# A change to a kernel

A Trainium2 kernel in raw Bass. Each change is traced through the code before it is run; then its result is given, and at the end why.

## The inputs

The reference program's inputs, by name, type and shape:

~~~text
L0_attn_hidden_states: float32 [8, 512, 128]
L0_attn_Wq: float32 [128, 128]
L0_attn_bq: float32 [128]
L0_attn_Wk: float32 [128, 128]
L0_attn_bk: float32 [128]
L0_attn_Wv: float32 [128, 128]
L0_attn_bv: float32 [128]
L0_attn_Wo: float32 [384, 128]
L0_attn_bo: float32 [128]
L0_attn_Wg: float32 [128, 3]
L0_attn_bg: float32 [3]
L0_attn_Wc: float32 [512, 128]
L0_attn_bc: float32 [128]
L0_attn_Ws: float32 [128, 1]
L0_attn_bs: float32 [1]
L0_ffn_Wq: float32 [1024, 128]
L0_ffn_keys: float32 [8, 32, 2, 64]
L0_ffn_W_down: float32 [8192, 128]
L0_ffn_W_up: float32 [8192, 128]
~~~

## The kernel

This version passes the check below. Parts that the changes do not touch are left out, as marked.

~~~python
from contextlib import ExitStack
import concourse.bass as bass
from concourse import mybir
from concourse.alu_op_type import AluOpType as ALU
F32 = mybir.dt.float32
BF16 = mybir.dt.bfloat16
ACT = mybir.ActivationFunctionType
AX_X = mybir.AxisListType.X
P = 128
RATIO = 4
SELECT_K = 64
WINDOW = 32
# ... lines 13 to 15 left out
HEADS = 8
# ... lines 17 to 19 left out
VECS = 2 * HEADS
SLOTS = 22
PAIRS = [(5, 0), (6, 0), (7, 0), (0, 7), (0, 6), (0, 5), (0, 4), (0, 3), (0, 2), (0, 1), (2, 0),
# ... lines 23 to 26 left out
CANDS = len(PAIRS)
THIRDS = CANDS - 1 - 2 * SLOTS
TWO = 2 * CANDS
# ... lines 30 to 32 left out
for slot in range(SLOTS):
    held = PAIRS[slot:CANDS - 1:SLOTS]
# ... lines 35 to 54 left out
HALF_H = HEADS // 2
def program(nc, x, wq, bq, wk, bk, wv, bv, wo, bo, wg, bg, wc, bc, ws, bs,
            ffn_wq, ffn_keys, ffn_down, ffn_up, out):
    B, L, D = x.shape
    assert D == P and L % P == 0 and B % 2 == 0
    TB = L // P
    TILES = B * TB
# ... lines 62 to 66 left out
    LAST = 2
    SCALE = float((D // N_HEADS) ** -0.5)
    HK = HEADS * KEYS
    assert TB == 4 and BLOCKS == P and TB * WKEYS + CS <= 512 and 2 * HK <= 512
    ctx = ExitStack()
    with ctx:
# ... lines 73 to 105 left out
        fwq_sb = sb("fwq_sb", [P, HEADS, D])
        keys_sb = sb("keys_sb", [P, 2, P])
        keysT = sb("keysT", [P, HEADS, 2, KEYS])
# ... lines 109 to 114 left out
        rank_sum = sb("rank_sum", [P, HALF_H, CANDS])
        rank_first = sb("rank_first", [P, HALF_H])
        gaps_of = sb("gaps_of", [P, HALF_H, CANDS])
# ... lines 118 to 176 left out
        gap = [sb(f"gap{i}", [P, HEADS, CANDS]) for i in range(4)]
        slot_gap = sb("slot_gap", [P, HEADS, SLOTS])
        last8 = [sb(f"last8_{i}", [P, HEADS, 8]) for i in range(2)]
        past = sb("past", [P, HEADS, CANDS])
        side = sb("side", [P, HEADS, CANDS], BF16)
        sideT = sb("sideT", [P, L], BF16)
        squareT = sb("squareT", [P, L], BF16)
        out_by = sb("out_by", [P, HEADS, CANDS])
        drop = sb("drop", [P, HEADS, CANDS])
        den = [sb(f"den{i}", [P, HEADS]) for i in range(2)]
        rden = [sb(f"rden{i}", [P, HEADS]) for i in range(2)]
        prob = [sb(f"prob{i}", [P, HEADS, CANDS]) for i in range(2)]
        wgt = [sb(f"wgt{i}", [P, HEADS, CANDS]) for i in range(2)]
        wgt4 = sb("wgt4", [P, HEADS // 2, CANDS])
        wgt2 = [sb(f"wgt2_{i}", [P, 2, CANDS]) for i in range(2)]
        last_drop = sb("last_drop", [P, HEADS, CANDS])
        last_y = sb("last_y", [P, TB, D])
# ... lines 194 to 197 left out
        tanh_f = sb("tanh_f", [P, TB, D])
        tanh1_f = sb("tanh1_f", [P, TB, D])
        half_f = sb("half_f", [P, TB, D])
        y1 = sb("y1", [P, TB, D])
        y3 = sb("y3", [P, TB, D])
# ... lines 203 to 227 left out
        out_by_done, drop_done, prob_done, sum_done, rden_done = (
            sem(n) for n in ("out_by_done", "drop_done", "prob_done", "sum_done", "rden_done"))
        half_out = sem("half_out")
        wgt_done, wgt4_done, wgt2_done, c_ready, c_out = (
            sem(n) for n in ("wgt_done", "wgt4_done", "wgt2_done", "c_ready", "c_out"))
        last_past, last_square, last_kept, last_wgt = (
            sem(n) for n in ("last_past", "last_square", "last_kept", "last_wgt"))
        late_act, last_act, last_norm, last_step, last_done = (
            sem(n) for n in ("late_act", "last_act", "last_norm", "last_step", "last_done"))
        last_moments = [sem("last_moments0"), sem("last_moments1")]
        act_done, f_ready, tanh_done, f_out = sem("act_done"), sem("f_ready"), sem("tanh_done"), sem("f_out")
# ... lines 239 to 248 left out
        y_step, y_free, y_done, y_stored = sem("y_step"), sem("y_free"), sem("y_done"), sem("y_stored")
# ... lines 250 to 272 left out
        def _(sp):
# ... lines 274 to 280 left out
            for k, src in enumerate([bs[0:1], bg[0:1], bg[1:2], bg[2:3]]):
                sp.dma_start(bz_sb[k * B:(k + 1) * B, :],
                             src.rearrange("(a n) -> a n", a=1).to_broadcast([B, 1])).then_inc(zw_in, 16)
# ... lines 284 to 300 left out
            def store_y(b):
                sp.wait_ge(y_done, b + 1)
# ... lines 303 to 309 left out
            for k in range(TB // LAST):
                sp.wait_ge(last_done, k + 1)
                sp.dma_start(out_v[:, bass.ds(TILES - TB + LAST * k, LAST), :], last_y[:, bass.ts(k, LAST), :]
                             ).then_inc(y_stored, 16)
            sp.wait_ge(y_stored, 16 * (B - 1 + TB // LAST))
        @block.gpsimd
        def _(pool):
# ... lines 317 to 344 left out
            def place_constants():
# ... lines 346 to 350 left out
                nc.gpsimd.memset(unit_col[:, TWO:TWO + 1], (CANDS / 2 - TOPK) / (OWN - CANDS / 2))
                nc.gpsimd.tensor_copy(unit_col[:, 0:TWO], ident[:, 0:TWO])
                nc.gpsimd.tensor_scalar(part_neg[:, :, :], part_id[:, :, 0:TWO], -1.0, None, ALU.mult)
                nc.gpsimd.tensor_scalar(own_block[:, :], ident[:, 0:TWO], OWN, None, ALU.mult)
                place(2, nc.gpsimd.memset(neg_block[:, :], -0.5))
                nc.gpsimd.affine_select(out=neg_block[:, 0:CANDS], in_=neg_block[:, 0:CANDS], compare_op=ALU.is_ge,
                                        fill=0.0, base=CANDS - 1, pattern=[[0, CANDS]], channel_multiplier=-1)
                place(3, nc.gpsimd.affine_select(out=neg_block[:, CANDS:TWO], in_=neg_block[:, CANDS:TWO],
                                                 compare_op=ALU.is_ge, fill=0.0, base=-CANDS, pattern=[[0, CANDS]],
                                                 channel_multiplier=1))
                place(PLACES, nc.gpsimd.tensor_tensor(own_block[:, :], own_block[:, :], neg_block[:, :], ALU.add))
            for g, (b0, b1) in enumerate(NORM_GROUPS):
# ... lines 363 to 368 left out
                nc.gpsimd.tensor_tensor(prod1[:, t], mv1[:, t, 0], rstd1[:, t], ALU.mult).then_inc(pool_step, 1)
                pool.wait_ge(pool_step, 3 * g + 3)
                nc.gpsimd.tensor_scalar(nmr1[:, t], prod1[:, t], -1.0, None, ALU.mult).then_inc(norm1_ready, 1)
                pool.wait_ge(norm1_ready, g + 1)
                for b in range(b0, b1):
                    if b in POOL_NORMS:
                        for t in range(TB * b, TB * b + TB):
                            last = nc.gpsimd.tensor_scalar(xn_all[:, t, :], x_sb[:, t, :], rstd1[:, t:t + 1],
                                                           nmr1[:, t:t + 1], ALU.mult, ALU.add)
# ... lines 378 to 380 left out
            def order_constants():
                nc.gpsimd.memset(ones16[:, :], 1.0)
                nc.gpsimd.tensor_scalar(half_diag[:, :], ident[:, :], 0.5, None, ALU.mult)
# ... lines 384 to 389 left out
            def past_of(n):
# ... lines 391 to 393 left out
                nc.gpsimd.tensor_tensor(past[:, :, :], gap[n % 4][:, :, :],
                                        last8[n % 2][:, :, 7:8].to_broadcast([P, HEADS, CANDS]),
                                        ALU.subtract).then_inc(past_done, 1)
            def count_matrix():
                pool.wait_ge(ahead_done, 1)
                nc.gpsimd.tensor_tensor(count_q32[0:TWO, :], ahead[0:TWO, :], neg_block[0:TWO, :], ALU.mult)
                nc.gpsimd.tensor_tensor(count_q[0:TWO, :], ahead[0:TWO, :], neg_block[0:TWO, :],
                                        ALU.mult).then_inc(count_q_done, 1)
            def square_of(n):
# ... lines 403 to 405 left out
                nc.gpsimd.tensor_tensor(squareT[0:TWO, :], sideT[0:TWO, :], sideT[0:TWO, :], ALU.mult).then_inc(square_done, 1)
            def drop_of(n):
                pool.wait_ge(out_by_done, n + 1)
                if n >= 1:
                    pool.wait_ge(prob_done, n)
                nc.gpsimd.tensor_tensor(drop[:, :, :], gap[n % 4][:, :, :], out_by[:, :, :],
                                        ALU.add).then_inc(drop_done, 1)
            def weigh(n):
                pool.wait_ge(rden_done, n + 1)
                w = wgt[n % 2]
                nc.gpsimd.tensor_tensor(w[:, :, :], prob[n % 2][:, :, :],
                                        rden[n % 2][:, :].unsqueeze(2).to_broadcast([P, HEADS, CANDS]),
                                        ALU.mult).then_inc(wgt_done, 1)
            def add_halves(n):
                pool.wait_ge(wgt_done, n + 1)
                w = wgt[n % 2]
                nc.gpsimd.tensor_tensor(wgt4[:, :, :], w[:, 0:HEADS // 2, :], w[:, HEADS // 2:HEADS, :],
# ... lines 423 to 429 left out
            def gelu_times_weights(b):
                pool.wait_ge(c_out, b + 1)
                if b >= 1:
                    pool.wait_ge(f_ready, b)
                nc.gpsimd.tensor_tensor(actT[:, :], geluT[:, bass.ts(b, L)], c_sb[:, :],
                                        ALU.mult).then_inc(act_done, 1)
# ... lines 436 to 446 left out
            def normalise_gates():
                pool.wait_ge(gate_inv, 1)
                nc.gpsimd.tensor_tensor(gates[:, :, :, :].rearrange("p g t b -> p g (t b)"), gsig[:, :, :],
                                        gnorm[:, :].unsqueeze(1).to_broadcast([P, 3, TILES]),
                                        ALU.mult).then_inc(gate_step, 1)
                pool.wait_ge(gate_step, 5)
            def scale_probs(b):
                pool.wait_ge(rinv_done, b + 1)
                nc.gpsimd.tensor_tensor(rgate[:, 0:TB], rinv[:, 0:TB],
                                        gates[:, WIN, :, bass.ds(b, 1)].rearrange("p t a -> p (t a)"), ALU.mult)
                nc.gpsimd.tensor_tensor(rgate[:, TB:TB + 2], rinv[:, TB:TB + 2],
                                        gates[:, COMP:SEL + 1, 0, bass.ds(b, 1)].rearrange("p g a -> p (g a)"),
                                        ALU.mult).then_inc(rgate_done, 1)
                pool.wait_ge(rgate_done, b + 1)
                nc.gpsimd.tensor_tensor(p_win[:, :, :], p_win[:, :, :],
                                        rgate[:, 0:TB].unsqueeze(2).to_broadcast([P, TB, WKEYS]), ALU.mult)
                nc.gpsimd.tensor_tensor(p_cs[:, 0:BLOCKS], p_cs[:, 0:BLOCKS],
                                        rgate[:, TB:TB + 1].to_broadcast([P, BLOCKS]), ALU.mult)
                nc.gpsimd.tensor_tensor(p_cs[0:SELECT_K, BLOCKS:CS], p_cs[0:SELECT_K, BLOCKS:CS],
                                        rgate[0:SELECT_K, TB + 1:TB + 2].to_broadcast([SELECT_K, SELECT_K]),
                                        ALU.mult).then_inc(p_scaled, 1)
            def norm2(b):
                pool.wait_ge(squares2, b + 1)
                nc.gpsimd.tensor_scalar(var2[:, :], sq2[:, :], 1.0 / D, 4e-6, ALU.mult, ALU.add).then_inc(norm2_step, 1)
                pool.wait_ge(norm2_step, b + 1)
                nc.gpsimd.tensor_tensor(rstd2[:, :], var2[:, :], neg_half[:, 0:TB], ALU.pow).then_inc(norm2_ready, 1)
            def gate_silu(b):
                pool.wait_ge(f_out, b + 1)
                if b >= 1:
                    pool.wait_ge(y_step, 2 * b)
                nc.gpsimd.tensor_tensor(y1[:, :, :], tanh1_f[:, :, :], half_f[:, :, :], ALU.mult).then_inc(y_step, 1)
            def gate_attention(b):
                pool.wait_ge(y_step, 2 * b + 1)
                pool.wait_ge(s_done, b + 1)
                if b >= 1:
                    pool.wait_ge(y_done, b)
                nc.gpsimd.tensor_tensor(y3[:, :, :], y1[:, :, :], s_norm[b % 2][:, :, :],
                                        ALU.mult).then_inc(y_step, 1)
            def add_input(b):
                pool.wait_ge(y_step, 2 * b + 2)
                pool.wait_ge(y_free, b + 1)
                nc.gpsimd.tensor_tensor(y_sb[:, :, :], y3[:, :, :], x_sb[:, bass.ts(b, TB), :],
                                        ALU.add).then_inc(y_done, 1)
            def turn(n):
# ... lines 491 to 513 left out
                    drop_of(n - 3)
                    add_halves(n - 4)
                    add_quarters(n - 4)
                    square_of(n - 2)
                    norm2(b - 1)
                else:
                    past_of(n - 2)
                    if b >= 2:
                        gate_attention(b - 2)
                    weigh(n - 4)
                    drop_of(n - 3)
                    add_halves(n - 4)
                    square_of(n - 2)
                    add_quarters(n - 4)
                    if b >= 2:
                        add_input(b - 2)
            count_matrix()
            order_constants()
            past_of(0)
            past_of(1)
            square_of(0)
            add_one()
            drop_of(0)
            square_of(1)
            sum_gates()
            normalise_gates()
            for n in range(TB, TILES):
                turn(n)
            past_of(TILES - 2)
            drop_of(TILES - 3)
            weigh(TILES - 4)
            square_of(TILES - 2)
            scale_probs(B - 1)
            add_halves(TILES - 4)
            add_quarters(TILES - 4)
            drop_of(TILES - 2)
# ... lines 550 to 555 stand in the diff
                t = slice(LAST * k, LAST * k + LAST)
                pool.wait_ge(last_moments[k], 2)
# ... lines 558 to 567 stand in the diff
            for half in range(2):
                act.dma_start(fwq_sb[half * DKEY:(half + 1) * DKEY, :, :],
                              ffn_wq[bass.ts(half, HEADS * DKEY), :].rearrange("(h c) d -> c h d", h=HEADS)
                              ).then_inc(fwq_in, 16)
            def norm_rows(b):
                act.wait_ge(norm1_ready, 1 + [b0 <= b < b1 for b0, b1 in NORM_GROUPS].index(True))
                for t in range(TB * b, TB * b + TB):
                    last = nc.scalar.activation(xn_all[:, t, :], x_sb[:, t, :], ACT.Identity,
                                                bias=nmr1[:, t:t + 1], scale=rstd1[:, t:t + 1])
                last.then_inc(xn_done[b % 2], 1)
            act.wait_ge(consts, CONSTS)
            for at, length, i, j, di, dj in pair_runs(HALF_V):
                chosen = bass.AP(ident, (i * TOPK + j) % P, [[P, P], [0, 2], [di * TOPK + dj, length]])
                last = nc.scalar.activation(
                    expert_of[:, i // HALF_V, :].rearrange("p (k c) -> p k c", k=2)[:, :, at:at + length],
                    chosen, ACT.Copy)
            last.then_inc(expert_of_done, 1)
            def side_of(n):
                if n < TILES - 1:
                    act.wait_ge(past_done, n + 1)
                else:
                    act.wait_ge(last_past, 1)
                if n >= 1:
                    act.wait_ge(sideT_ready, n)
                nc.scalar.activation(side[:, :, :], past[:, :, :], ACT.Sign).then_inc(side_done, 1)
            def out_by_of(n):
                act.wait_ge(count_ready, n + 1)
                if n >= 1:
                    act.wait_ge(drop_done, n)
                nc.scalar.activation(out_by[:, :, :].rearrange("p h c -> p (h c)"), f_bank[:, 0:HEADS * CANDS], ACT.Relu,
                                     scale=OUT_SCALE).then_inc(out_by_done, 1)
            def take_sides(n):
                act.wait_ge(sideT_ready, n + 1)
                if n >= 1:
                    act.wait_ge(count_ready, n)
                src = f_bank if n < TILES - 1 else t_bank
                nc.scalar.activation(sideT[0:TWO, :], src[0:TWO, :], ACT.Copy).then_inc(sideT_out, 1)
            def take_topT(n):
                act.wait_ge(topT_ready, n + 1)
                nc.scalar.activation(topT[:, :], t_bank[:, 0:2 * P], ACT.Copy).then_inc(topT_out, 1)
            def take_gaps(n):
                act.wait_ge(gap_ready, n + 1)
                if n >= 4:
                    act.wait_ge(drop_done, n - 3)
                nc.scalar.activation(gap[n % 4][:, :, :].rearrange("p h c -> p (h c)"), t_bank[:, 0:HEADS * CANDS],
                                     ACT.Copy).then_inc(gap_out, 1)
# ... lines 614 to 628 left out
            for b in range(B):
                act.wait_ge(xt_full, b + 1)
                nc.scalar.activation(xT_all[:, bass.ts(b, L)], scratch[b % 2][:, :], ACT.Copy).then_inc(xt_out, 1)
                if b == 0:
                    act.wait_ge(consts, 3)
                    act.wait_ge(zw_in, 16 * ZW_DMAS)
                    for r in range(B):
                        last = nc.scalar.activation(zw_rows[:, r, :, r], zw_sb[:, :], ACT.Copy)
                    last.then_inc(zw_done, 1)
                if b == 3:
                    act.wait_ge(w_late, 16 * LATE_DMAS)
                    centre_outputs()
                if b == 4:
                    act.wait_ge(experts_ready, 1)
                    nc.scalar.activation(downT[:, :], c_bank[:, 0:TWO], ACT.Copy)
                    nc.scalar.activation(up_sb[:, :], c_bank[0:TWO, 2 * P:3 * P], ACT.Copy).then_inc(experts_in, 1)
                    nc.scalar.activation(ahead[0:TWO, :], c_bank[0:TWO, P:P + TWO], ACT.Sign,
                                         bias=half_col[0:TWO, 0:1]).then_inc(ahead_done, 1)
                    take_topT(0)
                if b + 2 in ACT_NORMS:
                    norm_rows(b + 2)
                if b == 5:
                    take_gaps(0)
            act.wait_ge(z_ready, 1)
            nc.scalar.activation(z_sb[:, :], z_bank[0:4 * B, :], ACT.Identity, bias=bz_sb[:, 0:1]).then_inc(z_done, 1)
            take_topT(1)
            side_of(0)
            take_gaps(1)
            act.wait_ge(count_full, 1)
            nc.scalar.activation(count_s[0:TWO + 1, :], c_bank[0:TWO + 1, P:P + TWO], ACT.Copy).then_inc(count_in, 1)
            for b in range(B):
                act.wait_ge(side_full, b + 1)
                nc.scalar.activation(geluT[:, bass.ts(b, L)], side_bank[b % 2][0:TWO, :],
                                     ACT.Gelu).then_inc(side_out, 1)
            act.wait_ge(w_late, 16 * LATE_DMAS)
            nc.scalar.activation(bqs_sb[:, :], bq_sb[:, :], ACT.Copy, scale=SCALE).then_inc(bqs_done, 1)
            act.wait_ge(bqs_done, 1)
            act.wait_ge(gate_ready, 1)
# ... lines 667 to 673 stand in the diff
                    act.wait_ge(wgt_done, n - 1)
                    act.wait_ge(rden_done, n - 1)
# ... lines 676 to 685 stand in the diff
                    src = scratch[m_unit(b, k) % 2][0:dst.shape[0], cols:cols + dst.shape[1]]
                    if bias is None:
                        last = nc.scalar.activation(dst, src, ACT.Copy)
                    else:
                        last = nc.scalar.activation(dst, src, ACT.Identity, bias=bias[:, 0:1], scale=scale)
                last.then_inc(unit_out, 1)
            def row_squares(b):
                act.wait_ge(out_ready, b + 1)
                for j in range(TB):
                    last = nc.scalar.activation(spare[:, j, :], out_bank[:, bass.ts(j, D)], ACT.Square,
                                                accum_out=sq2[:, j:j + 1])
                last.then_inc(squares2, 1)
            def norm_attention(b):
                act.wait_ge(norm2_ready, b + 1)
                if b >= 2:
                    act.wait_ge(y_step, 2 * (b - 2) + 2)
                for j in range(TB):
                    last = nc.scalar.activation(s_norm[b % 2][:, j, :], out_bank[:, bass.ts(j, D)], ACT.Copy,
                                                scale=rstd2[:, j:j + 1])
                last.then_inc(s_done, 1)
            def weights_out(b):
                act.wait_ge(c_ready, TB * b + TB)
                if b >= 1:
                    act.wait_ge(act_done, b)
                nc.scalar.activation(c_sb[:, :], c_bank[0:TWO, :], ACT.Copy).then_inc(c_out, 1)
            def silu_parts(b):
                act.wait_ge(f_ready, b + 1)
                if b >= 1:
                    act.wait_ge(y_step, 2 * b - 1)
                f_v = (e_bank if b < B - 2 else last_f)[:, :].rearrange("p (t d) -> p t d", t=TB)
                nc.scalar.activation(tanh_f[:, :, :], f_v, ACT.Tanh, scale=0.5).then_inc(tanh_done, 1)
                nc.scalar.activation(half_f[:, :, :], f_v, ACT.Copy, scale=0.5)
                act.wait_ge(tanh_done, b + 1)
                nc.scalar.activation(tanh1_f[:, :, :], tanh_f[:, :, :], ACT.Identity, bias=1.0).then_inc(f_out, 1)
            def take_queries(b):
# ... lines 721 to 728 left out
            def last_exps(n):
# ... lines 730 to 733 left out
                act.wait_ge(wgt_done, n - 1)
                nc.scalar.activation(prob[n % 2][:, :, :], (drop if n < TILES - 1 else last_drop)[:, :, :], ACT.Exp,
                                     scale=-1.0).then_inc(prob_done, 1)
# ... lines 737 to 740 left out
            def last_tanh(k):
                act.wait_ge(f_ready, B + k)
                if k == 0:
                    act.wait_ge(y_step, 2 * (B - 2) + 1)
                t = slice(LAST * k, LAST * k + LAST)
                f_v = (last_f if k else f_bank)[:, :].rearrange("p (t d) -> p t d", t=TB)[:, t, :]
                nc.scalar.activation(tanh_f[:, t, :], f_v, ACT.Tanh, scale=0.5).then_inc(f_out, 1)
            def last_norms(k):
                act.wait_ge(last_moments[k], 5)
                for j in range(LAST * k, LAST * k + LAST):
                    half = nc.scalar.activation(s_norm[(B - 1) % 2][:, j, :], last_out[k][:, bass.ts(j, D)], ACT.Identity,
                                                bias=nmr2[:, j:j + 1], scale=rstd2[:, j:j + 1])
                half.then_inc(last_norm, 1)
# ... lines 754 to 788 left out
            def turn(n):
                b, j = divmod(n, TB)
                if j == 0:
                    out_by_of(n - 3)
                    unit(b - 1, U_V, [(vcs[:, :], 0, bv_sb, 1.0)])
                    take_topT(n - 1)
# ... lines 795 to 799 left out
                    take_gaps(n - 1)
                    block_exps(b - 1)
                    take_window_values(b - 1)
                    exps(n - 3)
                    take_block_values(b - 1)
                elif j == 1:
                    out_by_of(n - 3)
                    take_topT(n - 1)
                    pick_matrix(b)
                    side_of(n - 2)
                    take_gaps(n - 1)
                    take_window_probs(b - 1)
                    take_sides(n - 2)
                    take_block_probs(b - 1)
                    if b >= 2:
                        silu_parts(b - 2)
                    exps(n - 3)
                    take_queries(b)
                elif j == 2:
                    out_by_of(n - 3)
                    side_of(n - 2)
                    take_topT(n - 1)
                    row_squares(b - 1)
                    take_sides(n - 2)
                    take_gaps(n - 1)
                    unit(b, U_KW, [(kw[:, :], 0, bk_sb, 1.0)])
                    exps(n - 3)
                    unit(b, U_VW, [(vw[:, :], 0, bv_sb, 1.0)])
                else:
                    take_topT(n - 1)
                    out_by_of(n - 3)
                    unit(b, U_SEL, [(xsel[:, :], 0, None, 1.0)])
                    side_of(n - 2)
                    take_gaps(n - 1)
                    norm_attention(b - 1)
                    unit(b, U_SELT, [(csT[:, BLOCKS:CS], 0, None, 1.0)])
                    take_sides(n - 2)
# ... lines 837 to 843 stand in the diff
            take_topT(2)
            take_sides(0)
            side_of(1)
            unit(0, U_KW, [(kw[:, :], 0, bk_sb, 1.0)])
            take_gaps(2)
            out_by_of(0)
            take_masks()
            unit(0, U_VW, [(vw[:, :], 0, bv_sb, 1.0)])
            take_rank()
            pick_matrix(0)
            take_sides(1)
            unit(0, U_COMP, [(csT[:, 0:BLOCKS], 0, bc_sb, 1.0)])
            unit(0, U_SEL, [(xsel[:, :], 0, None, 1.0)])
            unit(0, U_SELT, [(csT[:, BLOCKS:CS], 0, None, 1.0)])
            exps(0)
# ... lines 859 to 869 stand in the diff
            unit(B - 1, U_V, [(vcs[:, :], 0, bv_sb, 1.0)])
            side_of(TILES - 1)
            take_window_values(B - 1)
            out_by_of(TILES - 2)
            take_sides(TILES - 1)
            last_squares()
            take_block_values(B - 1)
            take_window_probs(B - 1)
            take_block_probs(B - 1)
            silu_parts(B - 2)
            last_exps(TILES - 2)
# ... lines 881 to 888 stand in the diff
                for j in range(TB):
                    last = nc.vector.bn_stats(st[:, j, :], src(j))
                last.then_inc(counter, 1)
                dve.wait_ge(counter, before + 1)
                for j in range(TB):
                    last = nc.vector.bn_aggr(mv[:, j, :], st[:, j, :])
                last.then_inc(done, 1)
            def row_stats(b):
                t = TB * b
                stats_of(lambda j: x_sb[:, t + j, :], st1[:, t:t + TB, :], mv1[:, t:t + TB, :], stats1, b, mean1)
            dve.wait_ge(consts, 2)
            for at, length, i, j, di, dj in pair_runs():
                last = nc.vector.tensor_tensor(rank_sum[:, :, at:at + length],
                                               bass.AP(ident, i, [[P, P], [2 * TOPK, HALF_H], [di, length]]),
                                               bass.AP(ident, TOPK + j, [[P, P], [2 * TOPK, HALF_H], [dj, length]]),
                                               ALU.add)
            last.then_inc(gaps_step, 1)
            nc.vector.tensor_tensor(rank_first[:, :], bass.AP(ident, 0, [[P, P], [2 * TOPK, HALF_H]]),
                                    bass.AP(ident, TOPK, [[P, P], [2 * TOPK, HALF_H]]), ALU.add).then_inc(gaps_step, 1)
            dve.wait_ge(x_in[0], 16)
            row_stats(0)
            dve.wait_ge(x_in[1], 16)
            row_stats(1)
            dve.wait_ge(consts, 3)
            dve.wait_ge(keysT_ready, 1)
            for half in range(2):
                c = slice(half * DKEY, (half + 1) * DKEY)
                last = nc.vector.tensor_copy(keysT[c, :, half, :], f_bank[c, 0:HK].rearrange("p (h k) -> p h k", k=KEYS))
            last.then_inc(keysT_out, 1)
            dve.wait_ge(norm1_ready, 1)
            for t in range(TB):
                last = nc.vector.tensor_scalar(xn_all[:, t, :], x_sb[:, t, :], rstd1[:, t:t + 1],
                                               nmr1[:, t:t + 1], ALU.mult, ALU.add)
            last.then_inc(xn_done[0], 1)
            dve.wait_ge(gaps_step, 2)
            nc.vector.tensor_tensor(gaps_of[:, :, :], rank_first[:, :].unsqueeze(2).to_broadcast([P, HALF_H, CANDS]),
# ... lines 925 to 930 left out
            def invert_sums(n):
                d = n % 2
                dve.wait_ge(prob_done, n + 1)
                if summed(n):
                    if n >= 2:
                        dve.wait_ge(rden_done, n - 1)
                    nc.vector.tensor_reduce(den[d][:, :], prob[d][:, :, :], AX_X, ALU.add).then_inc(sum_done, 1)
                    dve.wait_ge(sum_done, sums_until(n))
                if n >= 2:
                    dve.wait_ge(wgt_done, n - 1)
                nc.vector.reciprocal(rden[d][:, :], den[d][:, :]).then_inc(rden_done, 1)
# ... lines 942 to 967 left out
            def gaps_of_pairs(n):
# ... lines 969 to 971 left out
                first = t_bank[:, 0:HEADS * CANDS].rearrange("p (h c) -> p h c", c=CANDS)[:, :, 0:SLOTS]
                nc.vector.tensor_tensor(slot_gap[:, :, :], first, gap[n % 4][:, :, SLOTS:2 * SLOTS],
                                        ALU.min).then_inc(slot_gap_done, 1)
            def gaps_of_thirds(n):
                dve.wait_ge(slot_gap_done, 2 * n + 1)
                third = t_bank[:, 0:HEADS * CANDS].rearrange("p (h c) -> p h c", c=CANDS)[:, :, 2 * SLOTS:CANDS - 1]
                nc.vector.tensor_tensor(slot_gap[:, :, 0:THIRDS], third, slot_gap[:, :, 0:THIRDS],
                                        ALU.min).then_inc(slot_gap_done, 1)
            def last_gaps(n):
# ... lines 981 to 983 left out
                for h in range(HEADS):
# ... lines 985 to 1112 left out
            def late_gelu():
                dve.wait_ge(c_ready, TILES - TB)
                dve.wait_ge(f_ready, B - 2)
                nc.vector.tensor_tensor(actT[:, :], geluT[:, bass.ts(B - 2, L)], c_bank[0:TWO, :],
                                        ALU.mult).then_inc(late_act, 1)
            def last_past_of(m):
                dve.wait_ge(last8_done, m + 1)
                dve.wait_ge(side_done, m)
                nc.vector.tensor_tensor(past[:, :, :], gap[m % 4][:, :, :],
                                        last8[m % 2][:, :, 7:8].to_broadcast([P, HEADS, CANDS]),
                                        ALU.subtract).then_inc(last_past, 1)
            def last_gelu(k):
                tiles = slice(LAST * k * P, (LAST * k + LAST) * P)
                bank = c_bank if k else last_c
                dve.wait_ge(c_ready, TILES - TB + LAST * (k + 1))
                if k == 0:
                    dve.wait_ge(f_ready, B - 1)
                nc.vector.tensor_tensor(actT[:, tiles], geluT[:, bass.ds(b * L + LAST * k * P, LAST * P)],
                                        bank[0:TWO, tiles], ALU.mult).then_inc(last_act, 1)
            def last_stats(k):
                tiles = range(LAST * k, LAST * k + LAST)
                if k == 0:
                    dve.wait_ge(half_out, 1)
                else:
                    dve.wait_ge(out_ready, B)
                for j in tiles:
                    last = nc.vector.bn_stats(st2[:, j, :], last_out[k][:, bass.ts(j, D)])
                last.then_inc(last_moments[k], 1)
                dve.wait_ge(last_moments[k], 1)
                for j in tiles:
                    last = nc.vector.bn_aggr(mv2[:, j, :], st2[:, j, :])
                last.then_inc(last_moments[k], 1)
            def last_means(k):
                t = slice(LAST * k, LAST * k + LAST)
                dve.wait_ge(last_moments[k], 4)
                nc.vector.scalar_tensor_tensor(nmr2[:, t], mv2[:, t, 0], -1.0, rstd2[:, t],
                                               ALU.mult, ALU.mult).then_inc(last_moments[k], 1)
            def last_weigh(m):
                dve.wait_ge(rden_done, m + 1)
                dve.wait_ge(wgt4_done, m - 1)
                nc.vector.tensor_tensor(wgt[m % 2][:, :, :], prob[m % 2][:, :, :],
                                        rden[m % 2][:, :].unsqueeze(2).to_broadcast([P, HEADS, CANDS]),
# ... lines 1155 to 1161 stand in the diff
                f_v = (last_f if k else f_bank)[:, :].rearrange("p (t d) -> p t d", t=TB)[:, t, :]
                nc.vector.scalar_tensor_tensor(y1[:, t, :], f_v, 0.5, s_norm[b % 2][:, t, :],
                                               ALU.mult, ALU.mult).then_inc(last_step, 1)
# ... lines 1165 to 1177 stand in the diff
            invert_sums(n - 3)
            maxima(b)
            gaps_of_pairs(n)
            gaps_of_thirds(n)
            last_gaps(n)
            inverse_row_sums(b)
            last_past_of(n)
            invert_sums(n - 2)
            dve.wait_ge(count_ready, n + 1)
            nc.vector.scalar_tensor_tensor(last_drop[:, :, :].rearrange("p h c -> p (h c)"),
                                           t_bank[:, 0:HEADS * CANDS], OUT_SCALE,
# ... lines 1189 to 1202 stand in the diff
            last_half(1)
            last_finish(1)
        @block.tensor
        def _(pe):
            mm = nc.tensor.matmul
            def transpose_keys():
                pe.wait_ge(keys_in, 16)
                for t in range(2):
                    last = nc.tensor.transpose(f_bank[:, bass.ts(t, P)], keys_sb[:, t, :], ident[:, :])
                last.then_inc(keysT_ready, 1)
            def fold_weights():
                pe.wait_ge(fwq_in, 16 * FWQ_DMAS)
                pe.wait_ge(keysT_out, 1)
                for h in range(HEADS):
                    last = mm(sim_bank[1][:, bass.ts(h, 2 * KEYS)], fwq_sb[:, h, :],
                              keysT[:, h, :, :].rearrange("p s k -> p (s k)"), start=True, stop=True)
                last.then_inc(fold_ready, 1)
            def fill(u, after=None):
                if u >= 2:
                    pe.wait_ge(unit_out, u - 1)
                if after is not None:
                    pe.wait_ge(unit_out, after + 1)
                return scratch[u % 2]
            def transpose_rows(b):
                pe.wait_ge(xn_done[b % 2], b // 2 + 1)
                if b >= 2:
                    pe.wait_ge(xt_out, b - 1)
                for j in range(TB):
                    last = nc.tensor.transpose(scratch[b % 2][:, bass.ts(j, P)], xn_all[:, TB * b + j, :], ident[:, :])
                last.then_inc(xt_full, 1)
            def logits(b):
                pe.wait_ge(xt_out, b + 1)
                return mm(z_bank[0:4 * B, :], zw_rows[:, b, :, :].rearrange("p g r -> p (g r)"),
                          xT_all[:, bass.ts(b, L)], start=(b == 0), stop=(b == B - 1))
            def hidden(b):
# ... lines 1238 to 1256 left out
            def pair_gaps(n):
                pe.wait_ge(topT_out, n + 1)
                for k in range(2):
                    last = mm(t_bank[:, bass.ts(k, HALF_H * CANDS)], topT[:, bass.ts(k, P)],
                              gaps_of[:, :, :].rearrange("p h c -> p (h c)"), start=True, stop=True)
                last.then_inc(gap_ready, 1)
            def transpose_sides(n):
                pe.wait_ge(side_done, n + 1)
                dst = f_bank if n < TILES - 1 else t_bank
                if n == TILES - 1:
                    pe.wait_ge(slot_gap_done, 2 * TILES)
                elif n >= 1:
                    pe.wait_ge(out_by_done, n)
                for k in range(HEADS // 2):
                    last = mm(dst[0:TWO, bass.ts(k, P)], side[:, 2 * k:2 * k + 2, :].rearrange("p h c -> p (h c)"),
                              ident16[:, :], start=True, stop=True)
                last.then_inc(sideT_ready, 1)
            def count_places(n):
                pe.wait_ge(sideT_out, n + 1)
                if n < TILES - 1:
                    pe.wait_ge(square_done, n + 1)
                else:
                    pe.wait_ge(last_square, 1)
                dst = f_bank if n < TILES - 1 else t_bank
                for k in range(HEADS // 2):
                    o = dst[:, bass.ts(k, TWO)]
                    mm(o, sideT[0:TWO + 1, bass.ts(k, P)], count_s[0:TWO + 1, :], start=True, stop=False)
                    last = mm(o, squareT[0:TWO, bass.ts(k, P)], count_q[0:TWO, :], start=False, stop=True)
                last.then_inc(count_ready, 1)
            def expert_weights(n):
                dst = last_c if TILES - TB <= n < TILES - LAST else c_bank
                if n == TILES - TB:
                    pe.wait_ge(sim_used, 2 * (TILES - 1))
                elif n == TILES - LAST:
                    pe.wait_ge(late_act, 1)
                elif n >= TB and n % TB == 0:
                    pe.wait_ge(c_out, n // TB)
                o = dst[0:TWO, bass.ts(n % TB, P)]
                if n < TILES - LAST:
# ... lines 1296 to 1302 stand in the diff
                last.then_inc(c_ready, 1)
            def experts_out(b):
                pe.wait_ge(act_done, b + 1)
                pe.wait_ge(p_exp, b + 2)
                for j in range(TB):
                    last = mm(e_bank[:, bass.ts(j, D)], actT[:, bass.ts(j, P)], up_sb[:, :], start=True, stop=True)
                last.then_inc(f_ready, 1)
            def last_experts(ready, tiles, dst):
                pe.wait_ge(*ready)
                for j in tiles:
                    last = mm(dst[:, bass.ts(j, D)], actT[:, bass.ts(j, P)], up_sb[:, :], start=True, stop=True)
                last.then_inc(f_ready, 1)
            def project_window(b, k, w):
                o = fill(m_unit(b, k))
                mm(o[:, 0:WTOK], w[:, :], xT_all[:, bass.ds(b * L, WTOK)],
                   start=True, stop=True).then_inc(unit_full, 1)
            def project_blocks(b):
                o = fill(m_unit(b, U_COMP))
                rows = xT_all[:, bass.ts(b, L)].rearrange("p (c r) -> p r c", r=RATIO)
                for r in range(RATIO):
                    last = mm(o[:, 0:BLOCKS], wc_sb[:, r, :], rows[:, r, :], start=(r == 0), stop=(r == RATIO - 1))
                last.then_inc(unit_full, 1)
            def project_selected(b):
                pe.wait_ge(pick_done, b + 1)
                o = fill(m_unit(b, U_SEL))
                for j in range(TB):
                    last = mm(o[0:SELECT_K, 0:D], pick[:, j, :],
                              xn_all[:, bass.ds(b * TB + j, 1), :].rearrange("p a d -> p (a d)"),
                              start=(j == 0), stop=(j == TB - 1))
                last.then_inc(unit_full, 1)
            def transpose_selected(b):
                o = fill(m_unit(b, U_SELT), m_unit(b, U_SEL))
                nc.tensor.transpose(o[:, 0:SELECT_K], xsel[:, :], ident[0:SELECT_K, 0:SELECT_K]).then_inc(unit_full, 1)
            def project_pairs(b):
                u = m_unit(b, U_QK)
                o = fill(u, u - 1)
# ... lines 1339 to 1383 left out
            def attention_out(b, tiles=range(TB)):
                if 0 in tiles:
                    pe.wait_ge(unit_out, m_unit(b, U_PTC) + 1)
                    if b >= 1:
                        pe.wait_ge(f_out, min(b, B - 2))
                    else:
                        pe.wait_ge(bo_put, 16 * TB)
                for j in tiles:
                    o = (out_bank if b < B - 1 else last_out[j // LAST])[:, bass.ts(j, D)]
# ... lines 1393 to 1560 left out
            attention_out(b, range(LAST))
            expert_weights(TILES - 3)
            attention_out(b, range(LAST, TB))
# ... lines 1564 to 1566 left out
            last_experts((last_act, 1), range(LAST), f_bank)
            pe.wait_ge(f_out, B - 1)
            last_experts((last_act, 2), range(LAST, TB), last_f)
# ... lines 1570 to 1587 left out
~~~

## The check

Each version is built for the chip and then run in the instruction-level simulator with its race detector on. The run must end, and the outputs must be finite and agree with the reference within bounds. A version can fail by a data race, a semaphore race, a deadlock, NaN or inf, wrong values, a read of memory that it has not written, or a refusal by the build. The simulator fills memory that was never written with NaN and refuses most reads of bytes that still belong to an earlier tile.

## Change 1, to the kernel above

~~~diff
--- before.py
+++ after.py
@@ -550,6 +550,10 @@
             weigh(TILES - 3)
             add_halves(TILES - 3)
             add_quarters(TILES - 3)
+            pool.wait_ge(rden_done, TILES - 1)
+            nc.gpsimd.tensor_tensor(wgt[0][:, :, :], prob[0][:, :, :],
+                                    rden[0][:, :].unsqueeze(2).to_broadcast([P, HEADS, CANDS]),
+                                    ALU.mult).then_inc(wgt_done, 1)
             gate_silu(B - 2)
             gate_attention(B - 2)
             def last_variances(k):
@@ -558,10 +562,10 @@
                 nc.gpsimd.tensor_scalar(var2[:, t], mv2[:, t, 1], 1.0, 4e-6, ALU.mult, ALU.add).then_inc(last_moments[k], 1)
                 pool.wait_ge(last_moments[k], 3)
                 nc.gpsimd.tensor_tensor(rstd2[:, t], var2[:, t], neg_half[:, t], ALU.pow).then_inc(last_moments[k], 1)
-            add_input(B - 2)
             pool.wait_ge(s_done, B - 1)
             last_variances(0)
             last_variances(1)
+            add_input(B - 2)
         @block.scalar
         def _(act):
             act.dma_start(keys_sb[:, :, :], ffn_keys.rearrange("(t h) k s c -> (h k) t (s c)", t=2)).then_inc(keys_in, 16)
@@ -667,7 +671,7 @@
             nc.scalar.activation(gexp[:, :, :, :],
                                  z_bank[:, 0:4 * TILES].rearrange("p (t g b) -> p g t b", g=4, b=B)[:, 1:4, :, :],
                                  ACT.Exp, scale=-1.0).then_inc(gate_exp, 1)
-            def exps(n):
+            def exps(n, heads=range(HEADS)):
                 d = n % 2
                 act.wait_ge(drop_done, n + 1)
                 if n >= 2:
@@ -676,10 +680,11 @@
                 if summed(n):
                     nc.scalar.activation(prob[d][:, :, :], drop[:, :, :], ACT.Exp, scale=-1.0).then_inc(prob_done, 1)
                     return
-                for h in range(HEADS):
+                for h in heads:
                     last = nc.scalar.activation(prob[d][:, h, :], drop[:, h, :], ACT.Exp, scale=-1.0,
                                                 accum_out=den[d][:, h:h + 1])
-                last.then_inc(prob_done, 1)
+                if HEADS - 1 in heads:
+                    last.then_inc(prob_done, 1)
             def unit(b, k, outs):
                 act.wait_ge(unit_full, m_unit(b, k) + 1)
                 for dst, cols, bias, scale in outs:
@@ -837,7 +842,12 @@
                     unit(b, U_COMP, [(csT[:, 0:BLOCKS], 0, bc_sb, 1.0)])
                     if n == TILES - 1:
                         unit(b, U_QK, [(qcs[:, :], 0, bqs_sb, SCALE), (kcs[:, :], CS, bk_sb, 1.0)])
-                    exps(n - 3)
+                    if n == TILES - 1:
+                        exps(n - 3, range(HEADS // 2))
+                        take_topT(n)
+                        exps(n - 3, range(HEADS // 2, HEADS))
+                    else:
+                        exps(n - 3)
                     if n < TILES - 1:
                         unit(b, U_QK, [(qcs[:, :], 0, bqs_sb, SCALE), (kcs[:, :], CS, bk_sb, 1.0)])
             take_queries(0)
@@ -859,11 +869,10 @@
             unit(0, U_QK, [(qcs[:, :], 0, bqs_sb, SCALE), (kcs[:, :], CS, bk_sb, 1.0)])
             for n in range(TB, TILES):
                 turn(n)
-            take_topT(TILES - 1)
             out_by_of(TILES - 3)
+            take_gaps(TILES - 1)
             side_of(TILES - 2)
             window_exps(B - 1)
-            take_gaps(TILES - 1)
             block_exps(B - 1)
             take_sides(TILES - 2)
             last_exps(TILES - 3)
@@ -881,8 +890,8 @@
             last_exps(TILES - 1)
             last_tanh(0)
             last_norms(0)
+            last_norms(1)
             last_tanh(1)
-            last_norms(1)
         @block.vector
         def _(dve):
             def stats_of(src, st, mv, counter, before, done):
@@ -1155,7 +1164,7 @@
                                         ALU.mult).then_inc(last_wgt, 1)
             def last_half(k):
                 t = slice(LAST * k, LAST * k + LAST)
-                dve.wait_ge(f_ready, B + k)
+                dve.wait_ge(f_out, B + k)
                 dve.wait_ge(last_norm, k + 1)
                 if k == 0:
                     dve.wait_ge(y_step, 2 * (B - 1))
@@ -1165,13 +1174,10 @@
             def last_finish(k):
                 t = slice(LAST * k, LAST * k + LAST)
                 dve.wait_ge(last_step, 2 * k + 1)
-                dve.wait_ge(f_out, B + k)
-                if k == 0:
-                    dve.wait_ge(y_done, B - 1)
-                nc.vector.scalar_tensor_tensor(y3[:, t, :], tanh_f[:, t, :], 1.0, y1[:, t, :],
+                nc.vector.scalar_tensor_tensor(y1[:, t, :], tanh_f[:, t, :], 1.0, y1[:, t, :],
                                                ALU.add, ALU.mult).then_inc(last_step, 1)
                 dve.wait_ge(last_step, 2 * k + 2)
-                nc.vector.tensor_tensor(last_y[:, t, :], y3[:, t, :],
+                nc.vector.tensor_tensor(last_y[:, t, :], y1[:, t, :],
                                         x_sb[:, TB * b + LAST * k:TB * b + LAST * (k + 1), :],
                                         ALU.add).then_inc(last_done, 1)
             late_gelu()
@@ -1189,14 +1195,13 @@
                                            gap[n % 4][:, :, :].rearrange("p h c -> p (h c)"),
                                            ALU.mult, ALU.max).then_inc(last_kept, 1)
             invert_sums(n - 1)
-            last_weigh(n - 1)
             invert_sums(n)
             last_weigh(n)
             last_gelu(0)
             last_stats(0)
             last_stats(1)
+            last_means(0)
             last_gelu(1)
-            last_means(0)
             last_means(1)
             last_half(0)
             last_finish(0)
@@ -1296,7 +1301,10 @@
                     pe.wait_ge(wgt2_done, n + 1)
                     last = nc.tensor.transpose(o, wgt2[n % 2][:, :, :].rearrange("p h c -> p (h c)"), ident[:, :])
                 else:
-                    pe.wait_ge(last_wgt, n - (TILES - LAST) + 1)
+                    if n == TILES - 1:
+                        pe.wait_ge(last_wgt, 1)
+                    else:
+                        pe.wait_ge(wgt_done, n + 1)
                     for h in range(0, HEADS, 2):
                         last = mm(o, wgt[n % 2][:, h:h + 2, :].rearrange("p h c -> p (h c)"),
                                   ident[:, :], start=(h == 0), stop=(h == HEADS - 2))
~~~

### Trace

1. Inventory, in diff order.
- Pool: a product into `wgt[0]` from `prob[0]`, `rden[0]`, after `rden_done` TILES-1, incrementing `wgt_done`.
- Pool: `add_input(B - 2)` moves behind both `last_variances`.
- ACT: `exps` takes `heads`; `prob_done` rises only when head 7 is included.
- ACT: turn TILES-1 splits `exps(TILES-4)` around `take_topT(TILES-1)`.
- ACT: `take_topT(TILES-1)` leaves the epilogue; `take_gaps(TILES-1)` moves ahead of `side_of(TILES-2)` and `window_exps`.
- ACT: `last_norms(1)` precedes `last_tanh(1)`.
- DVE: `last_half` waits on `f_out` instead of `f_ready`.
- DVE: `last_finish` loses its `f_out` and `y_done` waits; y1 replaces y3.
- DVE: `last_weigh(n - 1)` goes; `last_means(0)` precedes `last_gelu(1)`.
- PE: `expert_weights` waits on `wgt_done` for TILES-2 and on `last_wgt` 1 for TILES-1.

2. Is the Pool product the right tile? TB is 4, so TILES is even and TILES-2 has parity 0: `wgt[0]`, `prob[0]`, `rden[0]`. `weigh(TILES - 3)` brings `wgt_done` to TILES-2; the new one makes TILES-1, the value PE waits for at n = TILES-2 (`wgt_done, n + 1`). All operands are fp32 SBUF tiles, in the form `weigh` uses.

3. Read side: `rden_done` TILES-1 comes from `invert_sums(TILES-2)`, which waits `prob_done` TILES-1. So `last_exps(TILES-2)` and the reciprocal are ordered before Pool reads. Later writers, tile TILES-1, use index 1. The write of `wgt[0]` follows the read by `add_halves(TILES-4)` on Pool. The Trainium skill warns that consecutive Pool instructions do not order different Q7 cores; here `add_halves(TILES-3)`, between the two, waits for `wgt_done` TILES-2, the increment of `weigh(TILES-3)`, which Pool issues after `add_halves(TILES-4)`. The lines of `add_quarters` are left out; with that wait they are not needed for this conclusion.

4. Could the new `wgt_done` increment satisfy somebody early? Other late waits are `last_exps(TILES-1)` and `invert_sums(TILES-1)`, both for TILES-2, met by `weigh(TILES-3)`. They protect index 1, which the new product does not touch. All increments come from Pool in order, so the count means the same thing.

5. DVE now has only `last_weigh(TILES-1)`: `rden_done` TILES, `wgt4_done` TILES-2. That count covers `add_halves(TILES-3)`, the reader of `wgt[1]`. `last_wgt` becomes 1, and PE waits for exactly 1 at TILES-1. The removed call's `wgt4_done` TILES-3 wait guarded `wgt[0]`, now covered by step 3.

6. Does the new Pool wait form a cycle? It holds `gate_silu(B-2)` until `last_exps(TILES-2)` ran. ACT reaches that after `silu_parts(B-2)`, whose `y_step` wait is 2(B-2)-1, from batch B-3 and already issued by Pool. `last_tanh(0)`, which needs `gate_silu(B-2)` (`y_step` 2(B-2)+1), comes after `last_exps(TILES-1)`. DVE reaches `invert_sums(TILES-2)` through the count of tile TILES-1, fed by `last_past_of` and ACT, not by Pool's gates. `scale_probs(B-1)` is already ahead. No cycle in the printed lines.

7. Split `exps`: first call heads 0 to 3, no increment; second 4 to 7, then `prob_done` to TILES-3. Repeated waits on `drop_done`, `wgt_done` and `rden_done` are levels already met. If `summed(TILES-4)` were true, both calls would write everything and increment twice. The definition of `summed` is left out; nothing printed says it is true for that tile, and the passing `exps` has a per-head path.

8. `take_topT(TILES-1)` now stands before the second half. Could `topT_ready` TILES need `prob_done` TILES-3? On DVE, `invert_sums(n - 3)` with n = TILES-1 stands after `late_gelu()`, in the epilogue after the tile loop. The next tile-n item there is `gaps_of_pairs(n)`, which already needs the tile's gaps, so the top values precede it. Pool's `drop_of(TILES-3)` waits on `prob_done`, but feeds later exps only. `topT`'s old reader, `pair_gaps(TILES-2)`, finished before `take_gaps(TILES-2)` in the same turn. The PE order is left out.

9. `take_gaps(TILES-1)` waits `gap_ready` TILES and `drop_done` TILES-4. Pool passes `drop_of(TILES-5)` in turn TILES-2, so `gap[3]` is free. `pair_gaps(TILES-1)` waits only `topT_out` TILES. Would PE first do `transpose_sides(TILES-2)`, needing the later `side_of(TILES-2)`, or score work needing `window_exps`? Those calls lie in left-out PE lines. `out_by_of(TILES-3)` still comes before it. This remains the least supported place, but no printed line creates a cycle.

10. Tail counts. `silu_parts` takes `f_out` to B-1, `last_tanh(0)` to B, `last_tanh(1)` to B+1. `last_half(k)` waits B+k, and each `last_tanh(k)` itself waited `f_ready` B+k. So PE's writes to `f_bank` or `last_f` stay ordered before the DVE read. The ACT read of the same bank is now finished too, which the PSUM bank rule favours.

11. `last_finish` reads `tanh_f` after that stronger wait in `last_half`. The other removed wait, `y_done` B-1, protected y3 against `add_input(B-2)`. y3 is no longer written there. y1's last Pool reader is `gate_attention(B-2)`, covered by `y_step` 2(B-1) in `last_half(0)`. The in-place multiply uses identical patterns, after `last_step` 2k+1; the final add waits 2k+2. Values run 1, 2, 3, 4. All of y1's halves are written before being read.

12. Pool tail: `add_input(B-2)` waits for `y_step` 2B-2 and `y_free`; y3 stays intact. `last_variances` needs `last_moments[k]` 2 from DVE, and DVE no longer waits on `y_done`. SP's `store_y(B-2)` just comes later. `pool.wait_ge(s_done, B - 1)` still protects rstd2 against `norm_attention(B-2)`.

13. `last_norms(1)` before `last_tanh(1)`: moments[1] reaches 5 at `last_means(1)`. DVE issues stats(0), stats(1), means(0), gelu(1), means(1), then half(0). Gelu(1) needs `c_ready` TILES, fed by Pool's product and `last_wgt` 1, neither behind ACT's norms. Half(0) needs `f_out` B and `last_norm` 1, both issued earlier on ACT. `last_means(0)` needs Pool's variances(0), which do not depend on gelu(1). `last_tanh(1)` then needs `last_act` 2, already given. No ring.

14. Weighing: every printed wait for a moved or removed access has a replacement. The riskiest new access is Pool's write of `wgt[0]` read by PE, closed by `pe.wait_ge(wgt_done, n + 1)`. The remaining risk is a deadlock from the early `take_gaps` against the unseen PE order, or a doubled `prob_done` through `summed`. The expectation is a pass.

Verdict before the run: it passes the check (chance of passing: 80 in 100).

### Result

The version passed the check.

## Why change 1 passed

A near version failed with a data race:

~~~text
PsumBankConflict: PSUM bank conflict (core 0): DVE READ(sim1) and the earlier Activation READ(sim1) both use PSUM bank 1, partitions 0-31, and nothing orders them: the earlier instruction is Activation instruction #759 and engine DVE is only synchronized with Activation instructions through #758.
Prior Instruction I-2249 : ACT Activation wait:S[f_ready]>=9 out=[dt.float32@tanh_f_set+256:[[512, 128], [1, 256]]] in=[dt.float32@sim1_set+256:[[512, 128], [1, 256]], 0, 0.5, 0] func=ActivationFunctionType.Tanh  update:S[f_out]++1
[cut]
~~~

From that version to this one:

~~~diff
--- before.py
+++ after.py
@@ -551,4 +551,8 @@
             add_halves(TILES - 3)
             add_quarters(TILES - 3)
+            pool.wait_ge(rden_done, TILES - 1)
+            nc.gpsimd.tensor_tensor(wgt[0][:, :, :], prob[0][:, :, :],
+                                    rden[0][:, :].unsqueeze(2).to_broadcast([P, HEADS, CANDS]),
+                                    ALU.mult).then_inc(wgt_done, 1)
             gate_silu(B - 2)
             gate_attention(B - 2)
@@ -559,8 +563,8 @@
                 pool.wait_ge(last_moments[k], 3)
                 nc.gpsimd.tensor_tensor(rstd2[:, t], var2[:, t], neg_half[:, t], ALU.pow).then_inc(last_moments[k], 1)
-            add_input(B - 2)
             pool.wait_ge(s_done, B - 1)
             last_variances(0)
             last_variances(1)
+            add_input(B - 2)
         @block.scalar
         def _(act):
@@ -1161,5 +1165,5 @@
             def last_half(k):
                 t = slice(LAST * k, LAST * k + LAST)
-                dve.wait_ge(f_ready, B + k)
+                dve.wait_ge(f_out, B + k)
                 dve.wait_ge(last_norm, k + 1)
                 if k == 0:
@@ -1171,5 +1175,4 @@
                 t = slice(LAST * k, LAST * k + LAST)
                 dve.wait_ge(last_step, 2 * k + 1)
-                dve.wait_ge(f_out, B + k)
                 nc.vector.scalar_tensor_tensor(y1[:, t, :], tanh_f[:, t, :], 1.0, y1[:, t, :],
                                                ALU.add, ALU.mult).then_inc(last_step, 1)
@@ -1193,5 +1196,4 @@
                                            ALU.mult, ALU.max).then_inc(last_kept, 1)
             invert_sums(n - 1)
-            last_weigh(n - 1)
             invert_sums(n)
             last_weigh(n)
@@ -1300,5 +1302,8 @@
                     last = nc.tensor.transpose(o, wgt2[n % 2][:, :, :].rearrange("p h c -> p (h c)"), ident[:, :])
                 else:
-                    pe.wait_ge(last_wgt, n - (TILES - LAST) + 1)
+                    if n == TILES - 1:
+                        pe.wait_ge(last_wgt, 1)
+                    else:
+                        pe.wait_ge(wgt_done, n + 1)
                     for h in range(0, HEADS, 2):
                         last = mm(o, wgt[n % 2][:, h:h + 2, :].rearrange("p h c -> p (h c)"),
~~~

The easiest place to break was `last_half(1)`. It reads `last_f`, the bank that `last_tanh(1)` reads on ACT.

In the passing kernel `last_tanh(1)` stood before `last_norms(1)`. ACT is a strict FIFO, so `dve.wait_ge(last_norm, k + 1)` also put DVE behind the tanh. This change swaps the two calls, and `last_norm` 2 no longer covers it.

What keeps the order now is `dve.wait_ge(f_out, B + k)` in `last_half`. `silu_parts` brings `f_out` to B-1, `last_tanh(0)` to B and `last_tanh(1)` to B+1, the value awaited at k = 1. It also covers PE's writes, because each tanh waited for `f_ready` B+k.

The near version waited there on `f_ready`, and on `f_out` only later in `last_finish`. Its message names ACT #759, a Tanh with `S[f_ready]>=9` reading `sim1`, while DVE was synchronized only through #758. With output at `tanh_f` offset 256 this is `last_tanh(1)`. The DVE read is likely that of `last_half(1)`, which the message does not print.

The rule is in the message and in the Trainium skill's PSUM page: two engines may not touch one bank and quadrant unordered, and ScalarE-read with VectorE-read counts.

On a chip. No chip run of this version is shown, and a pass in the simulator leaves that open.

The trace in hindsight. Step 10 decided it: `f_out` B+k orders the DVE read after PE's writes and after ACT's read of the bank. It did not connect this to the swap; step 13 checked the swap for a ring only, although the swap is what made the wait necessary.

Step 1 is false in "`prob_done` rises only when head 7 is included": the `summed(n)` branch increments on every call. Step 7 states this correctly. Step 8 is false in "but feeds later exps only": `drop_of(TILES-3)` also brings `drop_done` to TILES-2, which `out_by_of(TILES-2)` awaits. That call stands after `take_topT(TILES-1)` on ACT, so the conclusion is not affected.

Steps 7, 8 and 9 rested on the left-out `summed`, DVE lines and PE order. The pass settles the doubled `prob_done` and the early `take_gaps` deadlock for this check. The recounted values, `wgt_done` TILES-1, `last_moments` 5 and `last_step` 1 to 4, agree with the code.

To carry over. When two instructions on an in-order engine swap places, check every consumer whose wait on the later one silently covered the earlier, including reads of a shared PSUM bank by ScalarE and VectorE.
